# A change to a kernel

A Trainium2 kernel in raw Bass. Each change is traced through the code before it is run; then its result is given, and at the end why.

## The inputs

The reference program's inputs, by name, type and shape:

~~~text
x: float32 [32, 512, 56, 56]
L0_conv_fc_w: float32 [32, 512]
L0_conv_abn_g: float32 [32]
L0_conv_abn_b: float32 [32]
L0_conv_abn_m: float32 [32]
L0_conv_abn_v: float32 [32]
L0_conv_ch_w: float32 [512, 32]
L0_conv_ch_b: float32 [512]
L0_conv_fl_w: float32 [512, 32]
L0_conv_fl_b: float32 [512]
L0_conv_kn_w: float32 [4, 32]
L0_conv_kn_b: float32 [4]
L0_conv_weight: float32 [4, 512, 512]
L0_conv_bn_g: float32 [512]
L0_conv_bn_b: float32 [512]
L0_conv_bn_m: float32 [512]
L0_conv_bn_v: float32 [512]
~~~

## The kernel

This version passes the check below.

~~~python
import concourse.bass as bass
from concourse import mybir
from contextlib import ExitStack
P = 128
GROUP = 16
HIDDEN = 32
KERNELS = 4
CHUNKS = 7
RING = 2 * CHUNKS
BANKS = 7
X_SCALE = 256.0
W_TOP = 2.0 ** 15
GN_EPS = 1e-5
BN_EPS = 1e-5
def columns(ct):
    sizes = [("fc", ct * HIDDEN), ("heads", (2 * ct + KERNELS) * HIDDEN), ("head_bias", 2 * ct + KERNELS),
             ("bn_v", ct), ("abn_v", HIDDEN), ("abn_g", HIDDEN), ("abn_b", HIDDEN), ("abn_m", HIDDEN),
             ("bn_g", ct), ("bn_b", ct), ("bn_m", ct), ("group", P), ("ident", P)]
    at, where = 0, {}
    for name, n in sizes:
        where[name] = (at, at + n)
        at += n
    return where, at
class Turn:
    def __init__(self, engine, i):
        self.engine, self.i, self.known = engine, i, {}
    def at(self, per_turn, c):
        if isinstance(self.i, int):
            return self.i * per_turn + c
        if per_turn not in self.known:
            self.known[per_turn] = self.engine.snap(self.i * per_turn)
        return self.known[per_turn] + c
def build(nc, x, wt, par, out):
    f32, f16 = mybir.dt.float32, mybir.dt.float16
    ALU, ACT, AX = mybir.AluOpType, mybir.ActivationFunctionType, mybir.AxisListType
    B, C, HW = x.shape
    CT = C // P
    COLS = HW // CHUNKS
    TURNS = B // 2
    HEADS = 2 * CT + KERNELS
    where, n_par = columns(CT)
    x_d = x.rearrange("b (t p) n -> b p t n", p=P)
    out_d = out.rearrange("b (t p) n -> b p t n", p=P)
    ctx = ExitStack()
    with ctx:
        def sb(name, shape, dt=f32):
            return ctx.enter_context(nc.sbuf_tensor(name, shape, dt))
        def sem(name):
            return ctx.enter_context(nc.semaphore(name))
        xs = sb("x_ring", [P, RING, CT, COLS])
        xn = sb("x_norm", [P, 2, CT, COLS])
        xhi = sb("x_hi", [P, 2, CT, COLS], f16)
        xlo = sb("x_lo", [P, 2, CT, COLS], f16)
        y = sb("y", [P, 2, CT, COLS])
        w = sb("weight", [P, KERNELS, CT, C])
        mix = sb("mixed_weight", [P, CT, C])
        whi = sb("w_hi", [P, 2, CT, C], f16)
        wlo = sb("w_lo", [P, 2, CT, C], f16)
        pa = sb("params", [P, n_par])
        ones = sb("ones", [P, P])
        bst = sb("chunk_stats", [P, 2, CT, CHUNKS, 6])
        SQ = 32
        mv = sb("mean_var", [P, SQ // 2, 2])
        turned = sb("turned_mean_var", [P, SQ])
        group_sum = sb("group_sums", [P, 2, SQ // GROUP])
        back = sb("group_mean_rows", [P, 2, SQ // GROUP, GROUP])
        away = sb("turned_deviation", [P, SQ])
        spread = sb("turned_spread", [P, SQ])
        grouped = sb("group_mean_var", [P, 2, SQ // 2, 2])
        gm = sb("group_mean", [P, CT])
        dev = sb("mean_deviation", [P, CT])
        ve = sb("var_eps", [P, CT])
        ln = sb("ln_var", [P, CT])
        r0 = sb("rstd_guess", [P, CT])
        tmp = sb("newton", [P, CT])
        rstd = sb("rstd", [P, CT])
        nscale = sb("norm_scale", [P, 2, CT])
        nbias = sb("norm_bias", [P, 2, CT])
        pooled = sb("pooled", [P, CT])
        fcp = sb("fc_pooled", [P, CT, HIDDEN])
        fcs = sb("fc_sums", [P, HIDDEN])
        hid = sb("hidden", [P, HIDDEN])
        prod = sb("head_products", [P, HEADS, HIDDEN])
        z = sb("logits", [P, HEADS])
        kmax = sb("kernel_max", [P, 1])
        ez = sb("exp_logits", [P, HEADS])
        sig = sb("sigmoids", [P, 2 * CT])
        ksum = sb("kernel_sum", [P, 1])
        katt = sb("kernel_att", [P, KERNELS])
        catt = sb("channel_att_scaled", [P, CT])
        oscale = sb("out_scale", [P, 2, CT])
        V36 = CT + HIDDEN
        v_all = sb("bn_vars", [P, V36])
        ln_all = sb("bn_ln", [P, V36])
        r_all = sb("bn_guess", [P, V36])
        t_all = sb("bn_newton", [P, V36])
        rs_all = sb("bn_rstd", [P, V36])
        inv = sb("bn_scale", [P, CT])
        arow = sb("abn_scale", [P, HIDDEN])
        obias = sb("out_bias", [P, CT])
        wsum = sb("weight_abs_sums", [P, 2 * KERNELS])
        wsum1 = sb("weight_abs_sum", [P, 1])
        wtop = sb("weight_top", [1, 1])
        wall = sb("weight_top_all", [P, 1])
        wscale = sb("weight_scale", [P, 1])
        acc = [ctx.enter_context(nc.psum_tensor(f"product_{k}", [P, 512], f32)) for k in range(BANKS)]
        small = ctx.enter_context(nc.psum_tensor("small", [P, 512], f32))
        hid_p = small[:, 256:256 + HIDDEN]
        top_row, top_all = small[0:1, 64:64 + P], small[:, 200:201]
        HALF_W = CT // 2 * C
        y_free = y[:, :, :, :].rearrange("p a t n -> p (a t n)")
        xhi0 = whi[:, 1].rearrange("p t c -> p (t c)")[:, 0:CT * COLS].rearrange("p (t n) -> p t n", t=CT)
        xlo0 = wlo[:, 1].rearrange("p t c -> p (t c)")[:, 0:CT * COLS].rearrange("p (t n) -> p t n", t=CT)
        xn0 = y[:, 1]
        awake = ones[:, :].bitcast(f16)
        def p_(name):
            return pa[:, where[name][0]:where[name][1]]
        params_in = sem("params_in")
        weight_in = [sem(f"weight_in_{j}") for j in range(2 * KERNELS)]
        chunk_in = [sem(f"chunk_in_{k}") for k in range(RING)]
        chunk_out = [sem(f"chunk_out_{k}") for k in range(RING)]
        tile_in = [sem(f"tile_in_{t}") for t in range(CT - 1)]
        order = sem("vector_order")
        stats_done = sem("stats_done")
        wsum_ready = sem("wsum_ready")
        catt_ready = sem("catt_ready")
        first_w_ready = sem("first_w_ready")
        wtop_ready = sem("wtop_ready")
        oscale_ready = sem("oscale_ready")
        const_ready = sem("const_ready")
        means_ready = sem("means_ready")
        mv_clear = sem("mv_clear")
        var_ready = sem("var_ready")
        norm_ready = sem("norm_ready")
        pooled_ready = sem("pooled_ready")
        logits_ready = sem("logits_ready")
        att_ready = sem("att_ready")
        mix_ready = sem("mix_ready")
        first_mix_ready = sem("first_mix_ready")
        wlo_ready = sem("wlo_ready")
        lo_ready = sem("lo_ready")
        add_done = sem("add_done")
        ln_ready = sem("ln_ready")
        guess_ready = sem("guess_ready")
        exp_ready = sem("exp_ready")
        mix0_ready = sem("mix0_ready")
        whi_ready = sem("whi_ready")
        abs_done = sem("abs_done")
        first_whi_ready = sem("first_whi_ready")
        xn_ready = sem("xn_ready")
        hi_ready = sem("hi_ready")
        evac_done = sem("evac_done")
        bn_order = sem("bn_order")
        bn_vars_ready = sem("bn_vars_ready")
        bn_guess_ready = sem("bn_guess_ready")
        bn_ready = sem("bn_ready")
        xn0_ready = sem("xn0_ready")
        first_hi_ready = sem("first_hi_ready")
        first_mix0_ready = sem("first_mix0_ready")
        half_in = [sem(f"half_in_{h}") for h in range(2)]
        tail_biased = sem("tail_biased")
        tail_done = [sem(f"tail_done_{t}") for t in range(CT)]
        tail_out = [sem(f"tail_out_{t}") for t in range(CT)]
        mm_done = sem("mm_done")
        top_moved = sem("top_moved")
        hid_done = sem("hid_done")
        block = ctx.enter_context(nc.Block())
        NORM_AHEAD, SPLIT_AHEAD = 2, 1
        EARLY_ADDS = 6
        @block.sync
        def _(sp):
            def load(b, slot):
                n = slot % CHUNKS
                sp.dma_start(xs[:, slot], x_d[b, :, :, n * COLS:(n + 1) * COLS]).then_inc(chunk_in[slot], 16)
            for slot in range(RING):
                if slot == CHUNKS:
                    sp.dma_start(pa[:, :], par).then_inc(params_in, 16)
                    for j in range(2 * KERNELS):
                        k, half = divmod(j, 2)
                        two = slice(half * CT // 2, (half + 1) * CT // 2)
                        sp.dma_start(w[:, k, two], wt[:, k, two]).then_inc(weight_in[j], 16)
                if slot == CHUNKS - 1:
                    cols = slice(slot * COLS, (slot + 1) * COLS)
                    for t in range(CT):
                        landed = tile_in[t] if t < CT - 1 else chunk_in[slot]
                        sp.dma_start(xs[:, slot, t], x_d[0, :, t, cols]).then_inc(landed, 16)
                else:
                    load(slot // CHUNKS, slot)
            def body(i, last, first=False):
                turn = Turn(sp, i)
                for s in range(RING - 1 if last else RING):
                    n = s % CHUNKS
                    b = 2 * i + s // CHUNKS
                    if first and s < EARLY_ADDS:
                        for h in range(2):
                            sp.wait_ge(half_in[h], 16 * (s + 1))
                    else:
                        sp.wait_ge(add_done, turn.at(2 * RING, 4 + 2 * (s + 1)))
                    sp.dma_start(out_d[b, :, :, n * COLS:(n + 1) * COLS], xs[:, s]).then_inc(chunk_out[s], 16)
                    if not last:
                        sp.wait_ge(chunk_out[s], turn.at(16, 16))
                        load(b + 2, s)
            body(0, False, True)
            with sp.Fori(1, TURNS - 1) as i:
                body(i, False)
            body(TURNS - 1, True)
            for t in range(CT):
                sp.wait_ge(tail_done[t], 1)
                sp.dma_start(out_d[B - 1, :, t, (CHUNKS - 1) * COLS:], xs[:, RING - 1, t]).then_inc(tail_out[t], 16)
            for s in range(RING):
                sp.wait_ge(chunk_out[s], 16 * (TURNS if s < RING - 1 else TURNS - 1))
            for t in range(CT):
                sp.wait_ge(tail_out[t], 16)
        @block.scalar
        def _(act):
            def norm(turn, f, t, fresh=False):
                u = f // CHUNKS % 2
                if t == 0:
                    act.wait_ge(norm_ready, turn.at(2, f // CHUNKS + 1))
                    if not fresh:
                        act.wait_ge(lo_ready, turn.at(RING, f - 1))
                ins = nc.scalar.activation(xn[:, f % 2, t], xs[:, f % RING, t], ACT.Identity,
                                           bias=nbias[:, u, t:t + 1], scale=nscale[:, u, t:t + 1])
                if t == CT - 1:
                    ins.then_inc(xn_ready, 1)
            def split(turn, f):
                act.wait_ge(xn_ready, turn.at(RING, f + 1))
                nc.scalar.activation(xhi[:, f % 2], xn[:, f % 2], ACT.Copy).then_inc(hi_ready, 1)
            def evacuate(turn, s, t, first):
                k = 4 * s + t
                u = s // CHUNKS
                act.wait_ge(mm_done, turn.at(4 * RING, k + 1))
                if first and s < 2 + EARLY_ADDS:
                    if s >= 2 and t % 2 == 0:
                        act.wait_ge(half_in[t // 2], 16 * (s - 1))
                elif t % 2 == 0:
                    act.wait_ge(add_done, turn.at(2 * RING, 2 * s + t // 2 + 1))
                nc.scalar.activation(y[:, s % 2, t], acc[k % BANKS][:, 0:COLS], ACT.Identity,
                                     bias=obias[:, t:t + 1], scale=oscale[:, u, t:t + 1]).then_inc(evac_done, 1)
            def guess(turn, b):
                act.wait_ge(var_ready, turn.at(2, b + 1))
                nc.scalar.activation(ln[:, :], ve[:, :], ACT.Ln).then_inc(ln_ready, 1)
                act.wait_ge(ln_ready, turn.at(2, b + 2))
                nc.scalar.activation(r0[:, :], ln[:, :], ACT.Exp, scale=-0.5).then_inc(guess_ready, 1)
            def exponentials(turn, b):
                act.wait_ge(logits_ready, turn.at(2, b + 1))
                nc.scalar.activation(ez[:, :], z[:, :], ACT.Exp, scale=-1.0).then_inc(exp_ready, 1)
            def first_mix(turn, b):
                act.wait_ge(att_ready, turn.at(2, b + 1))
                if b or not isinstance(turn.i, int):
                    act.wait_ge(wlo_ready, turn.at(2, b))
                nc.scalar.activation(mix[:, :, :], w[:, 0], ACT.Copy, scale=katt[:, 0:1]).then_inc(mix0_ready, 1)
            def split_weight(turn, b):
                act.wait_ge(mix_ready, turn.at(2, b))
                for t in range(CT):
                    nc.scalar.activation(whi[:, b % 2, t], mix[:, t], ACT.Copy,
                                         scale=catt[:, t:t + 1]).then_inc(whi_ready, 1)
            def top(j):
                k, half = divmod(j, 2)
                two = slice(half * CT // 2, (half + 1) * CT // 2)
                act.wait_ge(weight_in[j], 16)
                if j > 2:
                    act.wait_ge(abs_done, j - 2)
                room = y_free[:, j % 3 * HALF_W:(j % 3 + 1) * HALF_W].rearrange("p (t n) -> p t n", n=C)
                nc.scalar.activation(room, w[:, k, two], ACT.Abs, accum_out=wsum[:, j:j + 1]).then_inc(abs_done, 1)
            def first_hi(s, t):
                if s == 0 and t == 0:
                    act.wait_ge(norm_ready, 1)
                nc.scalar.activation(xhi0[:, t] if s == 0 else xhi[:, 1, t], xs[:, s, t], ACT.Identity,
                                     bias=nbias[:, 0, t:t + 1], scale=nscale[:, 0, t:t + 1]).then_inc(first_hi_ready, 1)
            def mix_first(o):
                cols = slice(o * P, (o + 1) * P)
                if o == 1:
                    act.wait_ge(att_ready, 1)
                nc.scalar.activation(mix[:, :, cols], w[:, 0, :, cols], ACT.Copy,
                                     scale=katt[:, 0:1]).then_inc(first_mix0_ready, 1)
            def weight_hi(o):
                cols = slice(o * P, (o + 1) * P)
                if o == 0:
                    act.wait_ge(catt_ready, 1)
                act.wait_ge(first_mix_ready, o + 1)
                for t in range(CT):
                    nc.scalar.activation(whi[:, 0, t, cols], mix[:, t, cols], ACT.Copy,
                                         scale=catt[:, t:t + 1]).then_inc(first_whi_ready, 1)
            act.preload_act_table_set("natural_log_exp_and_others")
            act.sem_inc(evac_done, BANKS)
            act.sem_inc(ln_ready, 1)
            act.sem_inc(guess_ready, 1)
            act.sem_inc(whi_ready, CT)
            act.sem_inc(mix0_ready, 1)
            act.sem_inc(xn_ready, 2)
            act.sem_inc(hi_ready, 2)
            start = Turn(act, 0)
            act.wait_ge(bn_vars_ready, 1)
            nc.scalar.activation(ln_all[:, :], v_all[:, :], ACT.Ln).then_inc(bn_guess_ready, 1)
            act.wait_ge(bn_guess_ready, 1)
            nc.scalar.activation(r_all[:, :], ln_all[:, :], ACT.Exp, scale=-0.5).then_inc(bn_guess_ready, 1)
            top(0)
            top(1)
            guess(start, 0)
            for j in range(2, 6):
                top(j)
            first_hi(0, 0)
            exponentials(start, 0)
            top(6)
            top(7)
            for t in range(1, CT):
                first_hi(0, t)
            mix_first(1)
            weight_hi(0)
            mix_first(2)
            first_hi(1, 0)
            first_hi(1, 1)
            weight_hi(1)
            first_hi(1, 2)
            first_hi(1, 3)
            mix_first(3)
            weight_hi(2)
            weight_hi(3)
            for t in range(CT):
                norm(start, 2, t, True)
            split(start, 2)
            act.wait_ge(oscale_ready, 1)
            def body(i, last, first=False):
                turn = Turn(act, i)
                early = {"guess": (3, 3), "exp": (4, 2), "mix": (4, 2), "split": (5, 3)}
                usual = {"guess": (3, 0), "exp": (4, 0), "mix": (4, 1), "split": (5, 2)}
                for s in range(RING):
                    n, b = s % CHUNKS, s // CHUNKS + 1
                    prepare = not (last and b == 2)
                    at = early if first and b == 1 else usual
                    for t in range(CT):
                        if t == 0 and not (first and s < 2) and not (last and s + SPLIT_AHEAD >= RING):
                            split(turn, s + SPLIT_AHEAD)
                        if not (last and s == RING - 1):
                            evacuate(turn, s, t, first)
                        if last and s == RING - 2:
                            nc.scalar.activation(xs[:, s + 1, t], xs[:, s + 1, t], ACT.Identity,
                                                 bias=obias[:, t:t + 1]).then_inc(tail_biased, 1)
                        if not (first and s == 0) and not (last and s + NORM_AHEAD >= RING):
                            norm(turn, s + NORM_AHEAD, t)
                        if prepare:
                            if (n, t) == at["guess"]:
                                guess(turn, b)
                            if (n, t) == at["exp"]:
                                exponentials(turn, b)
                            if (n, t) == at["mix"]:
                                first_mix(turn, b)
                            if (n, t) == at["split"]:
                                split_weight(turn, b)
            body(0, False, True)
            with act.Fori(1, TURNS - 1) as i:
                body(i, False)
            body(TURNS - 1, True)
        @block.vector
        def _(dve):
            done = [0]
            def step(ins):
                done[0] += 1
                ins.then_inc(order, 1)
            def after(turn):
                dve.wait_ge(order, turn.at(2 * STEPS, done[0]))
            STEPS = 31 + CT
            def stats(turn, f, t, alone=False):
                if alone and t < CT - 1:
                    dve.wait_ge(tile_in[t], 16)
                elif alone or t == 0:
                    dve.wait_ge(chunk_in[f % RING], turn.at(16, 16 * (f // RING + 1)))
                ins = nc.vector.bn_stats(bst[:, f // CHUNKS % 2, t, f % CHUNKS], xs[:, f % RING, t])
                if t == CT - 1:
                    ins.then_inc(stats_done, 1)
            def split(turn, f):
                dve.wait_ge(hi_ready, turn.at(RING, f + 1))
                nc.vector.tensor_tensor(xlo[:, f % 2], xn[:, f % 2], xhi[:, f % 2], ALU.subtract).then_inc(lo_ready, 1)
            def add(turn, s, half):
                dve.wait_ge(evac_done, turn.at(4 * RING, BANKS + 4 * s + 2 * half + 2))
                two = slice(2 * half, 2 * half + 2)
                nc.vector.tensor_tensor(xs[:, s, two], xs[:, s, two], y[:, s % 2, two], ALU.add).then_inc(add_done, 1)
            def newton(turn, r, guess_, v, t):
                step(nc.vector.tensor_tensor(t, guess_, guess_, ALU.mult))
                after(turn)
                step(nc.vector.tensor_tensor(t, t, v, ALU.mult))
                after(turn)
                step(nc.vector.tensor_scalar(t, t, -0.5, 1.5, ALU.mult, ALU.add))
                after(turn)
                step(nc.vector.tensor_tensor(r, guess_, t, ALU.mult))
                after(turn)
            def stats_complete(turn, b):
                dve.wait_ge(stats_done, turn.at(RING, CHUNKS * (b + 1)))
            def channel_means(turn, b):
                for t in range(CT):
                    ins = nc.vector.bn_aggr(mv[:, t], bst[:, b % 2, t].rearrange("p c k -> p (c k)"))
                ins.then_inc(means_ready, 1)
            def halves(tile):
                return tile.rearrange("p (g c) -> p g c", c=GROUP)
            def group_mean(turn, b):
                dve.wait_ge(means_ready, turn.at(2, b + 1))
                step(nc.vector.transpose(turned[:, :], mv[:, :, :].rearrange("p t k -> p (t k)")))
                after(turn)
                step(nc.vector.reduce_sum(group_sum[:, 0], halves(turned[:, :]), AX.X))
                after(turn)
                step(nc.vector.tensor_scalar(back[:, 0], group_sum[:, 0].unsqueeze(2).to_broadcast([P, SQ // GROUP, GROUP]),
                                             1.0 / GROUP, None, ALU.mult))
                after(turn)
            def group_var(turn, b):
                step(nc.vector.tensor_tensor(away[:, :], turned[:, :], back[:, 0].rearrange("p g c -> p (g c)"), ALU.subtract))
                after(turn)
                step(nc.vector.tensor_tensor(spread[:, :], away[:, :], away[:, :], ALU.mult))
                after(turn)
                step(nc.vector.reduce_sum(group_sum[:, 1], halves(spread[:, :]), AX.X))
                after(turn)
                step(nc.vector.tensor_scalar(back[:, 1], group_sum[:, 1].unsqueeze(2).to_broadcast([P, SQ // GROUP, GROUP]),
                                             1.0 / GROUP, None, ALU.mult))
                after(turn)
                step(nc.vector.transpose(grouped[:, :, :, :].rearrange("p j t k -> p (j t k)"),
                                         back[:, :, :, :].rearrange("p j g c -> p (j g c)")))
                after(turn)
                nc.vector.scalar_tensor_tensor(out=ve[:, :], in0=grouped[:, 0, 0:CT, 1], scalar=GN_EPS,
                                               in1=grouped[:, 1, 0:CT, 0], op0=ALU.add,
                                               op1=ALU.add).then_inc(var_ready, 1)
                step(nc.vector.tensor_tensor(dev[:, :], mv[:, 0:CT, 0], grouped[:, 0, 0:CT, 0], ALU.subtract))
                step(nc.vector.tensor_copy(gm[:, :], grouped[:, 0, 0:CT, 0]))
            def norms(turn, b):
                u = b % 2
                dve.wait_ge(guess_ready, turn.at(2, b + 2))
                newton(turn, rstd[:, :], r0[:, :], ve[:, :], tmp[:, :])
                step(nc.vector.tensor_scalar(nscale[:, u], rstd[:, :], X_SCALE, None, ALU.mult))
                step(nc.vector.tensor_tensor(pooled[:, :], dev[:, :], rstd[:, :], ALU.mult))
                after(turn)
                nc.vector.scalar_tensor_tensor(out=nbias[:, u], in0=gm[:, :], scalar=-1.0, in1=nscale[:, u],
                                               op0=ALU.mult, op1=ALU.mult).then_inc(norm_ready, 1)
                step(nc.vector.tensor_tensor(fcp[:, :, :], p_("fc").rearrange("p (t a) -> p t a", t=CT),
                                             pooled[:, :].unsqueeze(2).to_broadcast([P, CT, HIDDEN]), ALU.mult))
                after(turn)
                nc.vector.tensor_reduce(fcs[:, :], fcp[:, :, :].rearrange("p t a -> p a t"), AX.X,
                                        ALU.add).then_inc(pooled_ready, 1)
            def logits(turn, b):
                dve.wait_ge(hid_done, turn.at(2, b + 1))
                step(nc.vector.tensor_tensor(hid[:, :], hid_p, p_("abn_m"), ALU.subtract))
                after(turn)
                step(nc.vector.tensor_tensor(hid[:, :], hid[:, :], arow[:, :], ALU.mult))
                after(turn)
                step(nc.vector.tensor_tensor(hid[:, :], hid[:, :], p_("abn_b"), ALU.add))
                after(turn)
                step(nc.vector.scalar_tensor_tensor(out=prod[:, :, :],
                                                    in0=hid[:, :].unsqueeze(1).to_broadcast([P, HEADS, HIDDEN]),
                                                    scalar=0.0, in1=p_("heads").rearrange("p (j a) -> p j a", a=HIDDEN),
                                                    op0=ALU.max, op1=ALU.mult))
                after(turn)
                step(nc.vector.tensor_reduce(z[:, :], prod[:, :, :], AX.X, ALU.add))
                after(turn)
                step(nc.vector.tensor_tensor(z[:, :], z[:, :], p_("head_bias"), ALU.add))
                after(turn)
                step(nc.vector.reduce_max(kmax[:, :], z[:, 2 * CT:HEADS], AX.X))
                after(turn)
                nc.vector.tensor_scalar(z[:, 2 * CT:HEADS], z[:, 2 * CT:HEADS], kmax[:, 0:1], -1.0,
                                        ALU.subtract, ALU.mult).then_inc(logits_ready, 1)
            def attentions(turn, b):
                dve.wait_ge(exp_ready, turn.at(2, b + 1))
                step(nc.vector.tensor_scalar(sig[:, :], ez[:, 0:2 * CT], 1.0, None, ALU.add))
                step(nc.vector.reduce_sum(ksum[:, :], ez[:, 2 * CT:HEADS], AX.X))
                after(turn)
                step(nc.vector.reciprocal(sig[:, :], sig[:, :]))
                step(nc.vector.reciprocal(ksum[:, :], ksum[:, :]))
                after(turn)
                nc.vector.tensor_scalar(katt[:, :], ez[:, 2 * CT:HEADS], ksum[:, 0:1], None,
                                        ALU.mult).then_inc(att_ready, 1)
            def scaled_attentions(turn, b):
                after(turn)
                step(nc.vector.tensor_tensor(oscale[:, b % 2], sig[:, CT:2 * CT], inv[:, :], ALU.mult))
                return nc.vector.tensor_scalar(catt[:, :], sig[:, 0:CT], wscale[:, 0:1], W_TOP, ALU.mult, ALU.mult)
            def mix_kernel(turn, b, k):
                if k == 1:
                    dve.wait_ge(att_ready, turn.at(2, b + 1))
                    dve.wait_ge(mix0_ready, turn.at(2, b + 1))
                else:
                    after(turn)
                ins = nc.vector.scalar_tensor_tensor(out=mix[:, :, :], in0=w[:, k], scalar=katt[:, k:k + 1],
                                                     in1=mix[:, :, :], op0=ALU.mult, op1=ALU.add)
                if k == KERNELS - 1:
                    ins.then_inc(mix_ready, 1)
                else:
                    step(ins)
            def split_weight(turn, b, t):
                if t == 0:
                    dve.wait_ge(mix_ready, turn.at(2, b))
                dve.wait_ge(whi_ready, turn.at(2 * CT, CT * b + t + 1))
                ins = nc.vector.scalar_tensor_tensor(out=wlo[:, b % 2, t], in0=mix[:, t], scalar=catt[:, t:t + 1],
                                                     in1=whi[:, b % 2, t], op0=ALU.mult, op1=ALU.subtract)
                if t == CT - 1:
                    ins.then_inc(wlo_ready, 1)
                else:
                    step(ins)
            start = Turn(dve, 0)
            dve.sem_inc(add_done, 4 + 2 * EARLY_ADDS)
            nc.vector.memset(mv[:, :, :], 0.0).then_inc(mv_clear, 1)
            nc.vector.memset(ones[:, :], 1.0).then_inc(const_ready, 1)
            for f in range(CHUNKS):
                for t in range(CT):
                    stats(start, f, t, f == CHUNKS - 1)
            stats_complete(start, 0)
            dve.wait_ge(mv_clear, 1)
            channel_means(start, 0)
            group_mean(start, 0)
            group_var(start, 0)
            norms(start, 0)
            dve.wait_ge(bn_ready, 1)
            logits(start, 0)
            attentions(start, 0)
            def add_kernel(o, k):
                cols = slice(o * P, (o + 1) * P)
                if k == 1 and o:
                    dve.wait_ge(first_mix0_ready, o)
                else:
                    after(start)
                if o == 0:
                    for half in range(2):
                        dve.wait_ge(weight_in[2 * k + half], 16)
                ins = nc.vector.scalar_tensor_tensor(out=mix[:, :, cols], in0=w[:, k, :, cols],
                                                     scalar=katt[:, k:k + 1], in1=mix[:, :, cols],
                                                     op0=ALU.mult, op1=ALU.add)
                if k == KERNELS - 1:
                    ins.then_inc(first_mix_ready, 1)
                else:
                    step(ins)
            def first_split(o):
                cols = slice(o * P, (o + 1) * P)
                dve.wait_ge(first_mix_ready, o + 1)
                for t in range(CT):
                    dve.wait_ge(first_whi_ready, CT * o + t + 1)
                    nc.vector.scalar_tensor_tensor(out=wlo[:, 0, t, cols], in0=mix[:, t, cols],
                                                   scalar=catt[:, t:t + 1], in1=whi[:, 0, t, cols],
                                                   op0=ALU.mult, op1=ALU.subtract).then_inc(first_w_ready, 1)
            dve.wait_ge(att_ready, 1)
            for half in range(2):
                dve.wait_ge(weight_in[half], 16)
            step(nc.vector.tensor_scalar(mix[:, :, 0:P], w[:, 0, :, 0:P], katt[:, 0:1], None, ALU.mult))
            add_kernel(0, 1)
            dve.wait_ge(abs_done, 2 * KERNELS)
            nc.vector.reduce_sum(wsum1[:, :], wsum[:, :], AX.X).then_inc(wsum_ready, 1)
            add_kernel(0, 2)
            dve.wait_ge(top_moved, 1)
            nc.vector.reduce_max(wtop[:, :], top_row, AX.X).then_inc(wtop_ready, 1)
            add_kernel(0, 3)
            dve.wait_ge(top_moved, 2)
            step(nc.vector.tensor_scalar(wall[:, :], top_all, 1e-30, None, ALU.max))
            after(start)
            step(nc.vector.reciprocal(wscale[:, :], wall[:, :]))
            after(start)
            nc.vector.tensor_scalar(catt[:, :], sig[:, 0:CT], wscale[:, 0:1], W_TOP, ALU.mult,
                                    ALU.mult).then_inc(catt_ready, 1)
            add_kernel(1, 1)
            dve.wait_ge(catt_ready, 1)
            first_split(0)
            add_kernel(1, 2)
            add_kernel(1, 3)
            add_kernel(2, 1)
            first_split(1)
            step(nc.vector.tensor_scalar(inv[:, :], inv[:, :], wall[:, 0:1], 1.0 / (W_TOP * X_SCALE), ALU.mult, ALU.mult))
            after(start)
            nc.vector.tensor_tensor(oscale[:, 0], sig[:, CT:2 * CT], inv[:, :], ALU.mult).then_inc(oscale_ready, 1)
            add_kernel(2, 2)
            add_kernel(2, 3)
            add_kernel(3, 1)
            first_split(2)
            add_kernel(3, 2)
            add_kernel(3, 3)
            first_split(3)
            dve.wait_ge(xn0_ready, CT)
            dve.wait_ge(first_hi_ready, CT)
            nc.vector.tensor_tensor(xlo0, xn0, xhi0, ALU.subtract).then_inc(lo_ready, 1)
            dve.wait_ge(first_hi_ready, 2 * CT)
            dve.wait_ge(xn0_ready, 2 * CT)
            nc.vector.tensor_tensor(xlo[:, 1], xn[:, 1], xhi[:, 1], ALU.subtract).then_inc(lo_ready, 1)
            dve.sem_inc(wlo_ready, 1)
            split(start, 2)
            before = done[0]
            def stats_at(s, t):
                u, n = divmod(s, CHUNKS)
                near, far = CHUNKS * (u + 1), CHUNKS * (u + 2)
                whole = {(0, 0): near + 3, (0, 2): near + 4, (1, 0): near + 5, (1, 3): near + 6,
                         (2, 2): far, (4, 0): far + 1, (6, 2): far + 2}
                return [(whole[n, t], tile) for tile in range(CT)] if (n, t) in whole else []
            def first_stats_at(s, t):
                whole = {(0, 0): 7, (0, 1): 8, (0, 2): 9, (0, 3): 10, (2, 2): 11, (2, 3): 12, (3, 0): 13,
                         (6, 1): 14, (6, 2): 15, (6, 3): 16}
                return [(whole[s, t], tile) for tile in range(CT)] if (s, t) in whole else []
            def body(i, last, first=False):
                turn = Turn(dve, i)
                done[0] = before
                early = {"means": (3, 1), "mean": (3, 1), "var": (3, 1), "norms": (4, 0), "logits": (4, 2),
                         "att": (4, 3), "mix": [(5, 0), (5, 1), (5, 2)], "split": {(6, 0): (0, 1, 2, 3)}}
                usual = {"means": (2, 0), "mean": (2, 1), "var": (3, 0), "norms": (3, 1), "logits": (3, 3),
                         "att": (4, 1), "mix": [(4, 2), (5, 0), (5, 1)], "split": {(5, 3): (0, 1), (6, 0): (2, 3)}}
                for s in range(RING):
                    n, b = s % CHUNKS, s // CHUNKS + 1
                    prepare = not (last and b == 2)
                    at = early if first and b == 1 else usual
                    for t in range(CT):
                        if (n, t) == (2, 0) and prepare and at is usual:
                            stats_complete(turn, b)
                        if t == 0 and s and not (first and s - 1 < EARLY_ADDS):
                            add(turn, s - 1, 1)
                        for f, tile in (first_stats_at if first and s < CHUNKS else stats_at)(s, t):
                            if not (last and f >= RING):
                                stats(turn, f, tile)
                        if prepare and (n, t) == at["norms"]:
                            norms(turn, b)
                        if prepare and (n, t) == at["att"]:
                            attentions(turn, b)
                            step(scaled_attentions(turn, b))
                        if t == 1 and not (first and s < 2) and not (last and s + SPLIT_AHEAD >= RING):
                            split(turn, s + SPLIT_AHEAD)
                        if t == 2 and not (first and s < EARLY_ADDS) and not (last and s == RING - 1):
                            add(turn, s, 0)
                        if prepare:
                            if (n, t) == at["means"]:
                                if at is early:
                                    stats_complete(turn, b)
                                channel_means(turn, b)
                            if (n, t) == at["mean"]:
                                group_mean(turn, b)
                            if (n, t) == at["var"]:
                                group_var(turn, b)
                            if (n, t) == at["logits"]:
                                logits(turn, b)
                            if (n, t) in at["mix"]:
                                mix_kernel(turn, b, 1 + at["mix"].index((n, t)))
                            if (n, t) in at["split"]:
                                for j in at["split"][n, t]:
                                    split_weight(turn, b, j)
                    if s == CHUNKS - 1:
                        assert done[0] - before == STEPS, done[0] - before
                if not last:
                    add(turn, RING - 1, 1)
                    return
                for t in range(CT):
                    k = CT * (RING - 1) + t
                    dve.wait_ge(tail_biased, t + 1)
                    dve.wait_ge(mm_done, turn.at(4 * RING, k + 1))
                    nc.vector.scalar_tensor_tensor(out=xs[:, RING - 1, t], in0=acc[k % BANKS][:, 0:COLS],
                                                   scalar=oscale[:, 1, t:t + 1], in1=xs[:, RING - 1, t],
                                                   op0=ALU.mult, op1=ALU.add).then_inc(tail_done[t], 1)
            body(0, False, True)
            with dve.Fori(1, TURNS - 1) as i:
                body(i, False)
            body(TURNS - 1, True)
        @block.gpsimd
        def _(pool):
            done = [0]
            def step(ins):
                done[0] += 1
                ins.then_inc(bn_order, 1)
            def after():
                pool.wait_ge(bn_order, done[0])
            pool.wait_ge(params_in, 16)
            nc.gpsimd.tensor_scalar(v_all[:, :], pa[:, where["bn_v"][0]:where["abn_v"][1]], BN_EPS, None,
                                    ALU.add).then_inc(bn_vars_ready, 1)
            pool.wait_ge(bn_guess_ready, 2)
            step(nc.gpsimd.tensor_tensor(t_all[:, :], r_all[:, :], r_all[:, :], ALU.mult))
            after()
            step(nc.gpsimd.tensor_tensor(t_all[:, :], t_all[:, :], v_all[:, :], ALU.mult))
            after()
            step(nc.gpsimd.tensor_scalar(t_all[:, :], t_all[:, :], -0.5, 1.5, ALU.mult, ALU.add))
            after()
            step(nc.gpsimd.tensor_tensor(rs_all[:, :], r_all[:, :], t_all[:, :], ALU.mult))
            after()
            step(nc.gpsimd.tensor_tensor(inv[:, :], p_("bn_g"), rs_all[:, 0:CT], ALU.mult))
            step(nc.gpsimd.tensor_tensor(arow[:, :], p_("abn_g"), rs_all[:, CT:V36], ALU.mult))
            after()
            step(nc.gpsimd.tensor_tensor(obias[:, :], p_("bn_m"), inv[:, :], ALU.mult))
            after()
            nc.gpsimd.tensor_tensor(obias[:, :], p_("bn_b"), obias[:, :], ALU.subtract).then_inc(bn_ready, 1)
            pool.wait_ge(norm_ready, 1)
            for s in range(2):
                for t in range(CT):
                    if s == 0 and t == 0:
                        pool.wait_ge(abs_done, 2 * KERNELS)
                    nc.gpsimd.tensor_scalar(xn0[:, t] if s == 0 else xn[:, 1, t], xs[:, s, t],
                                            nscale[:, 0, t:t + 1], nbias[:, 0, t:t + 1],
                                            ALU.mult, ALU.add).then_inc(xn0_ready, 1)
            def add(s, half):
                pool.wait_ge(evac_done, BANKS + 4 * s + 2 * half + 2)
                if s:
                    pool.wait_ge(half_in[half], 16 * s)
                two = slice(2 * half, 2 * half + 2)
                pool.dma_start(xs[:, s, two], y[:, s % 2, two], accum_op=ALU.add).then_inc(half_in[half], 16)
            for s in range(EARLY_ADDS):
                for half in range(2):
                    add(s, half)
        @block.tensor
        def _(pe):
            def hidden(turn, b):
                pe.wait_ge(pooled_ready, turn.at(2, b + 1))
                nc.tensor.matmul(hid_p, ones[:, :], fcs[:, :], start=True, stop=True).then_inc(hid_done, 1)
            start = Turn(pe, 0)
            pe.wait_ge(params_in, 16)
            pe.wait_ge(const_ready, 1)
            hidden(start, 0)
            def keep_awake(n):
                for _ in range(n):
                    nc.tensor.matmul(acc[BANKS - 1][:, 0:2 * P], awake[:, 0:P], awake[:, :], start=True, stop=True)
            keep_awake(32)
            pe.wait_ge(wsum_ready, 1)
            nc.tensor.matmul(top_row, wsum1[:, 0:1], p_("ident"), start=True, stop=True).then_inc(top_moved, 1)
            keep_awake(4)
            pe.wait_ge(wtop_ready, 1)
            nc.tensor.matmul(top_all, ones[0:1, :], wtop[0:1, 0:1], start=True, stop=True).then_inc(top_moved, 1)
            keep_awake(10)
            def product(turn, s, o):
                k = 4 * s + o
                u = s // CHUNKS
                if o == 0:
                    if s % CHUNKS == 0:
                        pe.wait_ge(wlo_ready, turn.at(2, u + 1))
                    pe.wait_ge(lo_ready, turn.at(RING, s + 1))
                pe.wait_ge(evac_done, turn.at(4 * RING, k + 1))
                bank = acc[k % BANKS][:, 0:COLS]
                cols = slice(o * P, (o + 1) * P)
                for t in range(CT):
                    hi, lo = xhi[:, s % 2, t], xlo[:, s % 2, t]
                    nc.tensor.matmul(bank, whi[:, u, t, cols], hi, start=(t == 0), stop=False)
                    nc.tensor.matmul(bank, whi[:, u, t, cols], lo, start=False, stop=False)
                    ins = nc.tensor.matmul(bank, wlo[:, u, t, cols], hi, start=False, stop=(t == CT - 1))
                ins.then_inc(mm_done, 1)
            def first_part(s, o, low):
                k = CT * s + o
                hi, lo = (xhi0, xlo0) if s == 0 else (xhi[:, 1], xlo[:, 1])
                bank = acc[k % BANKS][:, 0:COLS]
                cols = slice(o * P, (o + 1) * P)
                if low:
                    pe.wait_ge(lo_ready, s + 1)
                    for t in range(CT):
                        ins = nc.tensor.matmul(bank, whi[:, 0, t, cols], lo[:, t], start=False, stop=(t == CT - 1))
                    ins.then_inc(mm_done, 1)
                    return
                pe.wait_ge(evac_done, k + 1)
                for t in range(CT):
                    pe.wait_ge(first_hi_ready, CT * s + t + 1)
                    pe.wait_ge(first_w_ready, CT * o + t + 1)
                    nc.tensor.matmul(bank, whi[:, 0, t, cols], hi[:, t], start=(t == 0), stop=False)
                    nc.tensor.matmul(bank, wlo[:, 0, t, cols], hi[:, t], start=False, stop=False)
            def first_products():
                for s, o in ((0, 0), (0, 1), (1, 0), (1, 1), (0, 2), (1, 2), (0, 3)):
                    first_part(s, o, False)
                for s, o in ((0, 0), (0, 1), (0, 2), (0, 3), (1, 0), (1, 1), (1, 2)):
                    first_part(s, o, True)
                first_part(1, 3, False)
                first_part(1, 3, True)
            def body(i, last, first=False):
                turn = Turn(pe, i)
                if first:
                    first_products()
                for s in range(2 if first else 0, RING):
                    n, b = s % CHUNKS, s // CHUNKS + 1
                    prepare = not (last and b == 2)
                    for o in range(CT):
                        product(turn, s, o)
                        if prepare and (n, o) == ((4, 1) if first and b == 1 else (3, 2)):
                            hidden(turn, b)
            body(0, False, True)
            with pe.Fori(1, TURNS - 1) as i:
                body(i, False)
            body(TURNS - 1, True)
def kernel(x, L0_conv_fc_w, L0_conv_abn_g, L0_conv_abn_b, L0_conv_abn_m, L0_conv_abn_v, L0_conv_ch_w, L0_conv_ch_b,
           L0_conv_fl_w, L0_conv_fl_b, L0_conv_kn_w, L0_conv_kn_b, L0_conv_weight, L0_conv_bn_g, L0_conv_bn_b,
           L0_conv_bn_m, L0_conv_bn_v):
    import numpy as np
    import concourse.bacc as bacc
    from concourse.bass_utils import run_bass_kernel_spmd
    x = np.asarray(x)
    B, C, H, W = x.shape
    CT = C // P
    where, n_par = columns(CT)
    f = np.float32
    par = np.zeros((P, n_par), f)
    def put(name, a):
        a = np.asarray(a)
        lo, hi = where[name]
        par[:, lo:hi] = a.reshape(-1, hi - lo)
    def by_channel(a):
        a = np.asarray(a)
        return np.swapaxes(a.reshape(CT, P, *a.shape[1:]), 0, 1)
    def everywhere(a):
        a = np.asarray(a)
        return np.broadcast_to(a, (P, *a.shape))
    put("fc", by_channel(np.asarray(L0_conv_fc_w).T))
    put("heads", np.concatenate([by_channel(L0_conv_ch_w), by_channel(L0_conv_fl_w), everywhere(L0_conv_kn_w)], 1))
    put("head_bias", np.concatenate([by_channel(L0_conv_ch_b), by_channel(L0_conv_fl_b), everywhere(L0_conv_kn_b)], 1))
    for name, a in (("g", L0_conv_abn_g), ("b", L0_conv_abn_b), ("m", L0_conv_abn_m), ("v", L0_conv_abn_v)):
        put("abn_" + name, everywhere(a))
    for name, a in (("g", L0_conv_bn_g), ("b", L0_conv_bn_b), ("m", L0_conv_bn_m), ("v", L0_conv_bn_v)):
        put("bn_" + name, by_channel(a))
    put("group", np.kron(np.eye(P // GROUP, dtype=f), np.full((GROUP, GROUP), 1.0 / GROUP, f)))
    put("ident", np.eye(P, dtype=f))
    wt = np.ascontiguousarray(np.asarray(L0_conv_weight).reshape(KERNELS, C, CT, P).transpose(3, 0, 2, 1))
    nc = bacc.Bacc("TRN2", target_bir_lowering=False, num_devices=1)
    arrays = {"x": np.ascontiguousarray(x.reshape(B, C, H * W)), "wt": wt, "par": par}
    args = [nc.dram_tensor(n, a.shape, mybir.dt.from_np(a.dtype), kind="ExternalInput").ap() for n, a in arrays.items()]
    out = nc.dram_tensor("out", (B, C, H * W), mybir.dt.float32, kind="ExternalOutput").ap()
    build(nc, *args, out)
    r = run_bass_kernel_spmd(nc, [arrays], core_ids=[0])
    return r.results[0]["out"].reshape(B, C, H, W)
~~~

## The check

Each version is built for the chip and then run in the instruction-level simulator with its race detector on. The run must end, and the outputs must be finite and agree with the reference within bounds. A version can fail by a data race, a semaphore race, a deadlock, NaN or inf, wrong values, a read of memory that it has not written, or a refusal by the build. The simulator fills memory that was never written with NaN and refuses most reads of bytes that still belong to an earlier tile.

## Change 1, to the kernel above

~~~diff
--- before.py
+++ after.py
@@ -672,7 +672,7 @@
             after()
             nc.gpsimd.tensor_tensor(obias[:, :], p_("bn_b"), obias[:, :], ALU.subtract).then_inc(bn_ready, 1)
             pool.wait_ge(norm_ready, 1)
-            for s in range(2):
+            for s in (1, 0):
                 for t in range(CT):
                     if s == 0 and t == 0:
                         pool.wait_ge(abs_done, 2 * KERNELS)
~~~

### Trace

1. The single hunk, in the GpSimd block, turns `for s in range(2):` into `for s in (1, 0):`. It touches the writes to `xn0` (which is `y[:, 1]`) and `xn[:, 1]`, the reads of `xs[:, 0]` and `xs[:, 1]`, the place of `pool.wait_ge(abs_done, 2 * KERNELS)`, and which write carries which of the eight increments of `xn0_ready`.

2. New order on the Pool queue with CT = 4 (`mix_first(3)` and the four column blocks of P fit C = 512). After `norm_ready` ≥ 1 the instructions are `xn[:, 1, 0..3]` from `xs[:, 1, 0..3]`, carrying increments 1 to 4. Then `abs_done` ≥ 8 is awaited, and `xn0[:, 0..3]` from `xs[:, 0, 0..3]` carry increments 5 to 8. Before the change, increments 1 to 4 belonged to `xn0`.

3. Does writing `xn[:, 1]` before the `abs_done` wait collide with anything? The Abs scratch is `room = y_free[...]`, in `y` alone. `xn` is a separate tensor. ACT's `first_hi(1, t)` writes `xhi[:, 1, t]`, not `xn`. The first ACT writes to `xn` are `norm(start, 2, t, True)`, into `xn[:, 0]`. The first ACT write to `xn[:, 1]` is for f = 3, behind `lo_ready` ≥ 2, which the DVE raises after its own read of `xn[:, 1]` behind `xn0_ready` ≥ 8. This closes.

4. Are the inputs of the early s = 1 instructions ready? `xs[:, 1]` landed before `stats(start, 1, 0)` passed `chunk_in[1]` on the DVE, and `norm_ready` follows through `stats_done` and the chain to `norms`. `nscale` and `nbias` for u = 0 are the same in both iterations. The last write to them, `nbias`, carries `norm_ready`; `nscale` was awaited by `after(turn)` before it. This closes too.

5. Is the scratch still protected for `xn0`? The condition `s == 0 and t == 0` still holds on the first `xn0` write, so `abs_done` ≥ 8 precedes all writes of `y[:, 1]`. No loss there.

6. Now the readers. The DVE runs `dve.wait_ge(xn0_ready, CT)`, then `dve.wait_ge(first_hi_ready, CT)`, then `tensor_tensor(xlo0, xn0, xhi0, ALU.subtract)`. The value 4 is now met by the four `xn[:, 1, t]` writes. Increments 5 to 8, from the instructions that write `xn0`, are not awaited until `dve.wait_ge(xn0_ready, 2 * CT)`, which stands after the subtraction.

7. Does some other wait on the DVE cover the `xn0` writes? Preceding waits there are `first_mix_ready`, `first_whi_ready`, `first_mix0_ready`, `abs_done`, `top_moved`, `catt_ready`, `att_ready`, `weight_in`, `exp_ready`, `hid_done` and the DVE's own `order`. None is raised by Pool after its `norm_ready` wait. `bn_ready` is from Pool but precedes this loop. `first_hi_ready` is raised by ACT, which reads `xs` and waits on nothing from Pool's loop. So no path leads from the `xn0[:, t]` writes to the read; the engines are independent and synchronise only through semaphores, as the Trainium skill's architecture page states.

8. Does likely timing order it? The DVE does the mixing and four splits first, so Pool may well be finished by then and the values right. That is not an ordering: the wait for 4 guarantees only the s = 1 writes. A write of `y[:, 1]` by Pool and a read by the DVE are left unordered, for all four t.

9. Is `xn0_ready` itself raced? All eight increments come from one queue and the waits are monotone, 4 then 8; the instruction-to-increment map changed, not the producers. The total is still 8, so the second wait passes and nothing hangs. `evacuate` of s = 1 into `y[:, 1]` needs `mm_done` ≥ 5, whose matmuls need `lo_ready` ≥ 2, itself after `xn0_ready` ≥ 8; that write stays ordered.

10. Weighing: operands, shapes and space are unchanged. The fault found is the DVE's read of `xn0` against Pool's `xn0` writes, missed by `wait_ge(xn0_ready, CT)`. Old Abs data could also make the values wrong if timing slipped, but the unordered pair exists on every schedule. The forecast is that the race detector reports a data race on `y[:, 1]`.

Verdict before the run: it fails with a data race (chance of passing: 5 in 100).

### Result

The version failed with a data race.

~~~text
RaceCondition: Single-core race (core 0)
READ(y) without proper synchronization with prior op WRITE(y) which is Pool instruction #19, but this READ is only synchronized with Pool instructions through #18.
Prior Instruction I-2791 :  PL TensorScalarPtr wait:S[abs_done]>=8 out=[dt.float32@y_set+1792:[[3584, 128], [1, 448]]] in=[dt.float32@x_ring_set:[[25088, 128], [1, 448]], dt.float32@norm_scale_set:[[8, 128], [1, 1]], dt.float32@norm_bias_set:[[8, 128], [1, 1]]] op0=AluOpType.mult reverse0=False op1=AluOpType.add reverse1=False apply_transpose=False is_tensor_scalar_addr=False is_scalar_tensor_tensor=False is_tensor_tensor_scan=False negate_second_output=False  update:S[xn0_ready]++1
Current Instruction I-1701 : DVE TensorTensor wait:S[first_hi_ready]>=4 out=[dt.float16@w_lo_set+2048:[[4096, 128], [1, 1792]]] in=[dt.float32@y_set+1792:[[3584, 128], [1, 1792]], dt.float16@w_hi_set+2048:[[4096, 128], [1, 1792]]] op=AluOpType.subtract  update:S[lo_ready]++1
~~~

## Trying a fix

Step 6 found it. Pool #19 is the write of `xn0[:, 0]`, at `y` offset 1792, behind `abs_done` >= 8. The DVE's `wait_ge(xn0_ready, CT)` reaches only #18, the last `xn[:, 1]` write, so the `xlo0` subtraction must await all 2 * CT increments.

~~~diff
--- before.py
+++ after.py
@@ -567,5 +567,5 @@
             add_kernel(3, 3)
             first_split(3)
-            dve.wait_ge(xn0_ready, CT)
+            dve.wait_ge(xn0_ready, 2 * CT)
             dve.wait_ge(first_hi_ready, CT)
             nc.vector.tensor_tensor(xlo0, xn0, xhi0, ALU.subtract).then_inc(lo_ready, 1)
~~~

Waiting for eight covers the four `xn0` writes, and Pool's new order stays. None of those increments waits on `lo_ready`, so no cycle arises. The later identical wait is merely redundant. Pool's reads of `xs[:, 0]` now precede `lo_ready` 1, and thus the evacuations before the accumulating DMA. `y[:, 1]` is rewritten only after `mm_done` 5, behind `lo_ready` 2. No space or count total changes; a hidden second fault seems unlikely. Chance of passing: 96 in 100.

The patched version passed the check.

The run confirms that awaiting all eight increments orders the reads of `xn0` after Pool's writes; the patched version was not run on a chip. The patch cures the fault and keeps the change whole. It adds no order beyond the need, since Pool issues the `xn0` writes last. The first subtraction cannot overlap Pool's s = 1 writes, which follows from the new order. A separate semaphore for the `xn0` writes, awaited at CT, is another mend, provided that the later wait on `xn0_ready` is lowered from `2 * CT` to `CT`; otherwise it would never be met.

## Why change 1 failed

Where the compute instructions of one engine's in-order queue raise every increment of a semaphore, as Pool's do for `xn0_ready`, a count of n stands for the first n of those instructions in issue order. In the original kernel s = 0 ran first, so the value 4 meant exactly the four `xn0` writes.

On a chip the engines also synchronise only through semaphores, as the Trainium skill's architecture page states, so the DVE could read old Abs scratch. Whether Pool's timing would hide this was not run.

The trace in hindsight. The cause was the one forecast. Steps 6 and 7 decided it and hold: the first matched increments to writes, and the second found no other DVE wait that covers Pool's `xn0` writes. The result settles step 8's doubt about timing: the checker judges order, not luck. It also bears out step 5, since the reported Pool write carries the `abs_done` ≥ 8 wait. Steps 3 and 4, that the early s = 1 writes are safe, agree with the patched version, which keeps that order and passed. No second fault showed.

To carry over. When a loop whose instructions all increment one semaphore is reordered, map each increment to its new producer and check that every partial-count wait still covers the bytes read after it.
